# A change to a kernel

A Trainium2 kernel in Tile for eight cores. Each change is traced through the code before it is run; then its result is given, and at the end why.

## The inputs

From the reference program:

~~~python
kernel_name = 'mk_adj_resnorm_d1_adj_r2_1f7e69'
_drawn_inputs = setup_float32
def setup_float32(seed: int=0):
    np.random.seed(seed)
    _w = jnp.asarray
    def _rec_inputs():
        import jax
        import jax.numpy as jnp
        _gk = jax.random.key(0)
        x = -0.0001071 + 1.001 * jax.random.normal(jax.random.fold_in(_gk, 1), (8, 1500, 64), jnp.float32)
        _w = (1.0 + jnp.arange(1500, dtype=jnp.float32)) ** (-0.5)
        _w = _w / _w.mean()
        _pij = jnp.clip(0.0106667 * _w[:, None] * _w[None, :], 0.0, 1.0)
        _a = jax.random.uniform(jax.random.fold_in(_gk, 2), (8, 1500, 1500)) < _pij
        _af = _a.astype(jnp.float32)
        adj = _af
        return (x, adj)
    x, adj = _rec_inputs()
    def _L0_gnn_setup():
        import jax, jax.numpy as jnp
        import numpy as np
        B, N, F = (2, 1500, 64)
        H, OUT, ATT = (4, 16, 16)
        DENSITY = 0.01
        key = jax.random.key(0)
        ks = jax.random.split(key, 6)
        h = jax.random.normal(ks[0], (B, N, F), dtype=jnp.float32)
        a = (jax.random.uniform(ks[1], (B, N, N)) < DENSITY).astype(jnp.float32)
        glorot = lambda k, shape: jax.random.uniform(k, shape, jnp.float32, -1.0, 1.0) * jnp.sqrt(6.0 / (shape[-2] + shape[-1]))
        kernel = glorot(ks[2], (H, F, OUT))
        attention_kernel = glorot(ks[3], (H, F, ATT))
        attention_kernel_2 = glorot(ks[4], (H, F, ATT))
        bias = jax.random.normal(ks[5], (1, 1, H, OUT), dtype=jnp.float32) * 0.01
        return {'h': h, 'a': a, 'kernel': kernel, 'attention_kernel': attention_kernel, 'attention_kernel_2': attention_kernel_2, 'bias': bias}
    _L0_gnn_all = _L0_gnn_setup()
    _L0_gnn_in = {k: v for k, v in _L0_gnn_all.items() if k in ('kernel', 'attention_kernel', 'attention_kernel_2', 'bias')}
    del _L0_gnn_all
    return {'x': x, 'adj': adj, 'L0_gnn_kernel': _L0_gnn_in['kernel'], 'L0_gnn_attention_kernel': _L0_gnn_in['attention_kernel'], 'L0_gnn_attention_kernel_2': _L0_gnn_in['attention_kernel_2'], 'L0_gnn_bias': _L0_gnn_in['bias']}
def setup_float32(seed=0):
    import zlib
    import numpy as np
    out = dict(_drawn_inputs(seed))
    spreads = {}
    factors = {'L0_gnn_bias': 7.56}
    for name, (base, spread) in spreads.items():
        noise = np.random.default_rng([zlib.crc32(name.encode()), seed]).standard_normal(out[name].shape)
        drawn = base * np.exp(spread * noise) if base else spread * noise
        out[name] = jnp.asarray(drawn.astype(out[name].dtype))
    for name, factor in factors.items():
        out[name] = (out[name] * factor).astype(out[name].dtype)
    return out
def setup_inputs():
    return {k: jnp.asarray(v).astype(jnp.bfloat16) for k, v in setup_float32(0).items()}
~~~

## The kernel

This version passes the check below.

~~~python
import concourse.bass as bass
import concourse.tile as tile
from concourse import mybir
F32 = mybir.dt.float32
BF16 = mybir.dt.bfloat16
ACTF = mybir.ActivationFunctionType
OP = mybir.AluOpType
AX = mybir.AxisListType
ET = mybir.EngineType
N = 1500
NT = 12
CH = [(0, 512), (512, 512), (1024, 476)]
MS = [min(128 * t, N - 128) for t in range(NT)]
PSC = 2.0 ** -11
ESC = 0.2 / PSC
def input_shard_spec():
    b = ("core_a", "core_b", "hbm")
    return {"x": (b, None, None), "adj": (b, None, None)}
def _units():
    pats = {
        0: [2, 2, "ft0", 2, 2, "fo1", 2, 2, "ft1", 2, 2, "fo2", 2, 2, "ft2", 2, 2, 2, "fs1", 2, 2, 2, "fs2",
            2, 2, 2, 1, 2, 2, 2, 1, 2],
        1: [2, 2, 1, 2, 2, 2, 1, 2, 2, 2, "T0", 2, 2, 2, 1, 2, 2, 2, 1, 2, 2, 2, 1, 2, 2, 2, 1, 2],
        2: [2, 2, 1, 2, 2, 2, 1, 2, 2, 2, "T1", 2, 2, 2, 1, 2, 2, 2, 1, 2, 2, 2, 1, 2, 2, 2, 1, 2],
    }
    units = []
    for c in range(3):
        heads = [(t, h) for t in range(NT) for h in (0, 2, 1, 3)]
        for it in pats[c]:
            if isinstance(it, int):
                take, heads = heads[:it], heads[it:]
                if take:
                    units.append(("H", c, take))
            elif it[0] == "T":
                units.append(("T", int(it[1])))
            else:
                units.append(("P", it[:2], int(it[2])))
        while heads:
            take, heads = heads[:2], heads[2:]
            units.append(("H", c, take))
    return units
def kernel(tc, ins, outs):
    nc = tc.nc
    x, adj = ins["x"], ins["adj"]
    kern, k1, k2, bias = (ins["L0_gnn_kernel"], ins["L0_gnn_attention_kernel"],
                          ins["L0_gnn_attention_kernel_2"], ins["L0_gnn_bias"])
    out = outs[0]
    with (
        tc.sbuf_pool(name="const", bufs=1) as cp,
        tc.sbuf_pool(name="work", bufs=3) as wp,
        tc.sbuf_pool(name="fin", bufs=2) as fp,
        tc.psum_pool(name="z2", bufs=3) as z2p,
        tc.psum_pool(name="z1", bufs=1) as z1p,
        tc.psum_pool(name="ap", bufs=1) as ap_,
        tc.manual_schedule(engines={ET.PE, ET.Activation, ET.DVE}),
    ):
        xn = cp.tile([128, 3, 4, 64], BF16, name="xn")
        ws = cp.tile([65, 4, 32], BF16, name="ws")
        wo = cp.tile([65, 4, 32], BF16, name="wo")
        wf = cp.tile([65, 4, 32], BF16, name="wf")
        nc.vector.memset(ws[:], 0.0)
        nc.vector.memset(wo[:], 0.0)
        nc.vector.memset(wf[:], 0.0)
        nc.sync.dma_start(out=xn[:, 0:2].rearrange("p c j f -> p c (j f)"),
                          in_=x[0, 0:1024, :].rearrange("(c p j) f -> p c (j f)", c=2, j=4))
        nc.sync.dma_start(out=wo[0:64, :, 0:16], in_=k2[:, :, :].rearrange("h f d -> f h d"))
        nc.sync.dma_start(out=ws[0:64, :, 0:16], in_=k1[:, :, :].rearrange("h f d -> f h d"))
        nc.sync.dma_start(out=xn[0:119, 2], in_=x[0, 1024:1500, :].rearrange("(p j) f -> p j f", j=4))
        nc.gpsimd.dma_start(out=wf[0:64, :, 0:16], in_=kern[:, :, :].rearrange("h f d -> f h d"))
        nc.gpsimd.dma_start(out=wf[64:65, :, 0:16], in_=bias[0, :, :, :])
        at = cp.tile([128, NT, 1504], BF16, name="at")
        atx = cp.tile([128, NT, 16], BF16, name="atx")
        first = [(0, 1), (1, 4), (4, 8), (8, 11)]
        rest = [(0, 4), (4, 8), (8, 11)]
        for ci, (n0, n1) in enumerate(((0, 512), (512, 1024), (1024, 1488))):
            for b0, b1 in (first if ci == 0 else rest):
                nc.sync.dma_start_transpose(out=at[:, b0:b1, n0:n1], in_=adj[0, n0:n1, 128 * b0:128 * b1])
            nc.sync.dma_start_transpose(out=at[:, 11:12, n0:n1], in_=adj[0, n0:n1, N - 128:N])
        nc.sync.dma_start_transpose(out=atx[:, 0:11, :], in_=adj[0, N - 16:N, 0:1408])
        nc.sync.dma_start_transpose(out=atx[:, 11:12, :], in_=adj[0, N - 16:N, N - 128:N])
        warm = cp.tile([128, 512], BF16, name="warm")
        nc.vector.memset(warm[:], 0.0)
        idb = cp.tile([128, 128], BF16, name="idb")
        nc.gpsimd.memset(idb[:], 0.0)
        nc.gpsimd.affine_select(out=idb[:], in_=idb[:], compare_op=OP.not_equal, fill=1.0, base=0,
                                pattern=[[-1, 128]], channel_multiplier=1)
        cc4 = cp.tile([128, 4], F32, name="cc4")
        nc.gpsimd.memset(cc4[:], 0.0)
        nc.gpsimd.affine_select(out=cc4[:], in_=cc4[:], compare_op=OP.not_equal, fill=-1.0625, base=-16,
                                pattern=[[-32, 4]], channel_multiplier=1)
        nc.gpsimd.tensor_copy(at[:, :, 1488:1500], atx[:, :, 4:16])
        ccol = cp.tile([128, 1], F32, name="ccol")
        nc.vector.reduce_sum(ccol[:], cc4[:], axis=AX.X)
        mask = [cp.tile([128, 1], F32, name=f"mask{i}") for i in range(2)]
        for i in range(2):
            for q in range(4):
                nc.vector.memset(mask[i][32 * q:32 * q + 32], 1.0 if q % 2 == i else 0.0)
        eshift = cp.tile([128, 1], F32, name="eshift")
        nc.vector.memset(eshift[:], ESC)
        epsc = cp.tile([128, 1], F32, name="epsc")
        nc.vector.memset(epsc[:], 1e-5)
        mhalf = cp.tile([128, 4], F32, name="mhalf")
        nc.vector.memset(mhalf[:], -0.5)
        nc.vector.memset(wo[64:65, :, 16:17], 1.0)
        nc.vector.memset(wf[64:65, :, 16:17], 1.0)
        xT = [cp.tile([65, 512], BF16, name=f"xT{c}") for c in range(3)]
        for c in range(3):
            nc.vector.memset(xT[c][64:65, :], 1.0)
        tb = cp.tile([65, 128], BF16, name="tb")
        fs1 = [cp.tile([128, 512], BF16, name=f"fs1{c}") for c in range(3)]
        fs2 = [cp.tile([128, 512], BF16, name=f"fs2{c}") for c in range(3)]
        fo = [[cp.tile([128, 512], BF16, name=f"fo{i}{c}") for c in range(3)] for i in range(2)]
        ft = [cp.tile([128, 4, 4, 32], BF16, name=f"ft{c}") for c in range(3)]
        res = [cp.tile([128, 4, 64], BF16, name=f"res{c}") for c in range(3)]
        nc.gpsimd.memset(res[2][:], 0.0)
        tl = cp.tile([128, 1], F32, name="tl")
        nc.scalar.activation(tl[:], epsc[:], ACTF.Exp, scale=-1.0)
        def flat(wt_):
            return wt_[:].rearrange("f h d -> f (h d)")
        wz = z2p.tile([128, 2, 512], F32, name="wz", tag="z2")
        def fill(n):
            for i in range(n):
                nc.tensor.matmul(wz[:, i % 2, :], lhsT=warm[:, 0:128], rhs=warm[:], start=True, stop=True)
        fill(6)
        pta = z1p.tile([64, 2, 128], BF16, name="pta", tag="z1")
        ptb = z2p.tile([64, 2, 128], BF16, name="ptb", tag="z2")
        pt12 = ap_.tile([64, 2, 4, 128], BF16, name="pt12", tag="agg")
        def trx(c, pt, js):
            w4 = CH[c][1] // 4
            for i, j in enumerate(js):
                nc.tensor.transpose(pt[:, i, 0:w4], xn[0:w4, c, j, :], idb[0:w4, 0:w4])
        def evx(eng, c, pt, js):
            w4 = CH[c][1] // 4
            o = xT[c][0:64, 0:4 * w4].rearrange("f (p j) -> f j p", j=4)[:, js[0]:js[-1] + 1]
            eng(o, pt[:, 0:len(js), 0:w4])
        def proj(dst, w_, c):
            w = CH[c][1]
            nc.tensor.matmul(dst[:, 0:w], lhsT=flat(w_), rhs=xT[c][:, 0:w], start=True, stop=True)
        def mkfs2(c):
            w = CH[c][1]
            nc.gpsimd.tensor_scalar(fs2[c][:, 0:w], fs1[c][:, 0:w], 0.25, ccol[:], OP.mult, OP.add)
        trx(0, pta, (0, 1))
        trx(0, ptb, (2, 3))
        trx(1, pt12[:, 0], range(4))
        evx(nc.vector.tensor_copy, 0, pta, (0, 1))
        evx(nc.scalar.copy, 0, ptb, (2, 3))
        pp0 = z2p.tile([128, 512], F32, name="pp0", tag="z2")
        pp1 = z1p.tile([128, 512], F32, name="pp1", tag="z1")
        proj(pp0, ws, 0)
        proj(pp1, wo, 0)
        trx(2, pt12[:, 1], range(4))
        nc.scalar.mul(fs1[0][:], pp0[:], PSC)
        nc.vector.tensor_scalar_mul(fo[0][0][:, 0:128], pp1[:, 0:128], mask[0][:])
        nc.vector.tensor_scalar_mul(fo[1][0][:, 0:128], pp1[:, 0:128], mask[1][:])
        mkfs2(0)
        def late0():
            nc.scalar.activation(fo[0][0][:, 128:512], pp1[:, 128:512], ACTF.Copy, scale=mask[0][:])
            nc.scalar.activation(fo[1][0][:, 128:512], pp1[:, 128:512], ACTF.Copy, scale=mask[1][:])
            evx(nc.scalar.copy, 1, pt12[:, 0], range(4))
            nc.vector.tensor_scalar_mul(tb[64:65, :], wf[64:65].rearrange("f h d -> f (h d)"), 1e-30)
        units = _units()
        U = len(units)
        s1 = [k for k, u in enumerate(units) if u[0] == "H" and len(u[2]) == 1]
        onact = set(s1[:-1])
        st = [dict() for _ in units]
        agg = [None] * 3
        asb = [None] * 3
        pending = []
        def mslice(t):
            if t < 11:
                return t // 4, 128 * (t % 4)
            return 2, MS[11] - 1024
        def emit_S(k):
            u = units[k]
            if u[0] == "H":
                _, c, hs = u
                w = CH[c][1]
                z = (z2p if len(hs) == 2 else z1p).tile([128, len(hs), 512], F32, name="z", tag=f"z{len(hs)}")
                st[k]["z"] = z
                for i, (t, h) in list(enumerate(hs)) * (3 if 1 < k < 14 else 2 if 1 < k < 28 else 1):
                    fc, o = mslice(t)
                    nc.tensor.matmul(z[:, i, 0:w], lhsT=fo[h % 2][fc][64 * (h // 2):64 * (h // 2) + 64, o:o + 128],
                                     rhs=fs1[c][64 * (h // 2):64 * (h // 2) + 64, 0:w], start=True, stop=True)
            elif u[0] == "P":
                z = z1p.tile([128, 512], F32, name="pz", tag="z1")
                st[k]["z"] = z
                if u[1] == "ft":
                    g = u[2]
                    for q in range(4):
                        fc, o = mslice(4 * g + q)
                        nc.tensor.matmul(z[:, 128 * q:128 * q + 128], lhsT=xT[fc][:, o:o + 128], rhs=flat(wf),
                                         start=True, stop=True)
                else:
                    proj(z, wo if u[1] == "fo" else ws, u[2])
            else:
                c = u[1]
                T = z1p.tile([128, 4, 4, 32], BF16, name="T", tag="z1")
                st[k]["z"] = T
                transT(c, T)
        def amask(k):
            _, c, hs = units[k]
            n0, w = CH[c]
            t0, t1 = hs[0][0], hs[-1][0]
            a = at[:, t0:t1 + 1, n0:n0 + w]
            if len(hs) == 2 and t0 == t1:
                a = a.broadcast_to((128, 2, w))
            return a
        def emit_relu(k):
            _, c, hs = units[k]
            w = CH[c][1]
            z = st[k]["z"]
            if k in onact:
                nc.scalar.activation(z[:, :, 0:w], z[:, :, 0:w], ACTF.Relu)
            else:
                nc.vector.scalar_tensor_tensor(z[:, :, 0:w], z[:, :, 0:w], 0.0, amask(k), OP.max, OP.add)
        def emit_S2(k):
            _, c, hs = units[k]
            w = CH[c][1]
            z = st[k]["z"]
            for i, (t, h) in enumerate(hs):
                fc, o = mslice(t)
                nc.tensor.matmul(z[:, i, 0:w], lhsT=fo[h % 2][fc][64 * (h // 2):64 * (h // 2) + 64, o:o + 128],
                                 rhs=fs2[c][64 * (h // 2):64 * (h // 2) + 64, 0:w], start=False, stop=True, skip_group_check=True)
        def emit_exp(k):
            _, c, hs = units[k]
            w = CH[c][1]
            z = st[k]["z"]
            L = len(hs)
            wt = wp.tile([128, L, 512], BF16, name="wt", tag=f"wt{L}", bufs=12 if L == 2 else 5)
            if k in onact:
                w0 = wp.tile([128, L, 512], BF16, name="w0", tag="w0", bufs=2)
                nc.scalar.activation(w0[:, :, 0:w], z[:, :, 0:w], ACTF.Exp, scale=ESC, bias=eshift[:])
                nc.gpsimd.tensor_tensor(wt[:, :, 0:w], w0[:, :, 0:w], amask(k), OP.mult)
            else:
                nc.scalar.activation(wt[:, :, 0:w], z[:, :, 0:w], ACTF.Exp, scale=ESC)
            st[k]["wt"] = wt
            for i, (t, h) in enumerate(hs):
                pending.append((k, c, t, h, wt[:, i, 0:w]))
        def emit_G(item):
            k, c, t, h, wv = item
            w = CH[c][1]
            if agg[c] is None:
                agg[c] = ap_.tile([128, 512], F32, name="agg", tag="agg")
                nc.tensor.matmul(agg[c][:, 0:w], lhsT=tb[64:65, :], rhs=xT[c][64:65, 0:w], start=True, stop=False,
                                 skip_group_check=True)
            if t == 11:
                lhsT = ft[2][:, 3, h, :]
            else:
                lhsT = ft[t // 4][:, t % 4, h, :]
            nc.tensor.matmul(agg[c][32 * h:32 * h + 32, 0:w], lhsT=lhsT, rhs=wv, start=False,
                             stop=(t == NT - 1), skip_group_check=True)
        def emit_asb(c):
            w = CH[c][1]
            asb[c] = fp.tile([128, 512], BF16, name="asb")
            nc.vector.tensor_copy(asb[c][:, 0:w], agg[c][:, 0:w])
        def transT(c, T):
            n0, w = CH[c]
            for j in range(4):
                nc.tensor.transpose(T[0:w // 4, j].rearrange("p h d -> p (h d)"),
                                    asb[c][:, 0:w].rearrange("q (p j) -> q j p", j=4)[:, j, :], idb[:])
        fin = {}
        def fin_start(c, T):
            P = CH[c][1] // 4
            f = fin[c] = dict(T=T, P=P)
            f["rc"] = fp.tile([128, 16, 1], F32, name="rc")
            f["y"] = fp.tile([128, 4, 64], F32, name="y")
            f["bs"] = fp.tile([128, 4, 6], F32, name="bs")
            f["mv"] = fp.tile([128, 4, 2], F32, name="mv")
            f["rs"] = fp.tile([128, 4], F32, name="rs")
        def fin_rc(c):
            f = fin[c]
            P = f["P"]
            f["Tm"] = f["T"][0:P].rearrange("p j h d -> p (j h) d")
            nc.vector.reciprocal(f["rc"][0:P], f["Tm"][:, :, 16:17])
        def fin_y(c, eng):
            f = fin[c]
            P, y = f["P"], f["y"]
            yv = y[0:P].rearrange("p j (h d) -> p (j h) d", h=4)
            nc.vector.scalar_tensor_tensor(yv, f["Tm"][:, :, 0:16], 0.0, f["rc"][0:P].broadcast_to((P, 16, 16)),
                                           OP.max, OP.mult)
            eng.tensor_tensor(y[0:P], y[0:P], xn[0:P, c], OP.add)
        def fin_stats(c):
            f = fin[c]
            P = f["P"]
            for j in range(4):
                nc.vector.bn_stats(f["bs"][0:P, j], f["y"][0:P, j])
            for j in range(4):
                nc.vector.bn_aggr(f["mv"][0:P, j], f["bs"][0:P, j])
        def fin_out(c, eng):
            f = fin[c]
            P, y, mv, rs = f["P"], f["y"], f["mv"], f["rs"]
            if c < 2:
                nc.gpsimd.tensor_tensor(rs[0:P], mv[0:P, :, 1], epsc[0:P].broadcast_to((P, 4)), OP.add)
                nc.gpsimd.tensor_tensor(rs[0:P], rs[0:P], mhalf[0:P], OP.pow)
            else:
                nc.scalar.activation(rs[0:P], mv[0:P, :, 1], ACTF.Sqrt, bias=epsc[0:P])
            eng.tensor_tensor(y[0:P], y[0:P], mv[0:P, :, 0:1].broadcast_to((P, 4, 64)), OP.subtract)
            if c == 2:
                nc.vector.reciprocal(rs[0:P], rs[0:P])
            eng.tensor_tensor(res[c][0:P], y[0:P], rs[0:P].rearrange("p (j o) -> p j o", o=1).broadcast_to((P, 4, 64)),
                              OP.mult)
        every = [cp.tile([128, 8, 256], BF16, name=f"every{c}") for c in range(3)]
        def exchange(c):
            n0, w = CH[c]
            with tc.collective(replica_groups=[list(range(8))], shared_outs=[every[c][:]], sems=1) as cc:
                (recv,) = cc.sems
                inc = cc.remote_dma_broadcast_einops(every[c][:], res[c][:].rearrange("p j d -> p (j d)"),
                                                     remote_sem=recv, repeat="R p f -> S p R f")
                cc.wait_inc(recv, inc, acquire=[every[c][:]])
            nc.sync.dma_start(out=out[:, n0:n0 + w, :].rearrange("b (p j) d -> p b (j d)", j=4),
                              in_=every[c][0:w // 4])
        last = {c: max(k for k, u in enumerate(units) if u[0] == "H" and u[1] == c) for c in range(3)}
        flushed = -1
        stage = {}
        heldS = []
        def is_z1(k):
            return units[k][0] != "H" or len(units[k][2]) == 1
        def is_act(k):
            return 0 <= k < U and k in onact
        emit_S(0)
        emit_S(1)
        emit_S(2)
        late0()
        for k in range(U + 6):
            kind = units[k][0] if k < U else None
            if kind == "H" and k not in onact:
                emit_relu(k)
            if k in stage:
                stage[k]()
            for c in range(3):
                if flushed >= c and asb[c] is None:
                    if k >= last[c] + 4:
                        emit_asb(c)
            if kind == "H":
                if not is_act(k):
                    emit_S2(k)
                    emit_exp(k)
            elif kind == "P":
                _, what, c = units[k]
                z = st[k]["z"]
                if what == "ft":
                    nc.scalar.copy(ft[c][:].rearrange("p t h d -> p (t h d)"), z[:])
                    if c == 0:
                        evx(nc.vector.tensor_copy, 2, pt12[:, 1], range(4))
                    if c == 2:
                        nc.gpsimd.memset(ft[2][0:36, 3], 0.0)
                else:
                    w = CH[c][1]
                    if what == "fo":
                        nc.scalar.activation(fo[0][c][:, 0:w], z[:, 0:w], ACTF.Copy, scale=mask[0][:])
                        nc.scalar.activation(fo[1][c][:, 0:w], z[:, 0:w], ACTF.Copy, scale=mask[1][:])
                    else:
                        nc.scalar.mul(fs1[c][:, 0:w], z[:, 0:w], PSC)
                        mkfs2(c)
            elif kind == "T":
                c = units[k][1]
                fin_start(c, st[k]["z"])
                fin_rc(c)
                stage[k + 1] = lambda c=c: fin_y(c, nc.gpsimd)
                stage[k + 3] = lambda c=c: fin_stats(c)
                stage[k + 4] = lambda c=c: (fin_out(c, nc.gpsimd), exchange(c))
            if is_act(k + 1):
                emit_relu(k + 1)
            while heldS:
                emit_S(heldS.pop())
            if is_act(k - 1):
                emit_S2(k - 1)
                emit_exp(k - 1)
            if k == last[2]:
                nc.scalar.activation(tl[:], eshift[:], ACTF.Sqrt)
            if k + 3 < U and not is_z1(k + 3):
                if is_act(k):
                    heldS.append(k + 3)
                else:
                    emit_S(k + 3)
            if 2 < k + 2 < U and is_z1(k + 2):
                emit_S(k + 2)
            def ready(it):
                lag = 3 if it[0] in onact else 2
                c = it[1]
                return it[0] + lag <= k and (c == 0 or asb[c - 1] is not None)
            if k + 1 >= U or is_z1(k + 1) or any(last[c] + 3 <= k <= last[c] + 4 for c in range(3)):
                while pending and ready(pending[0]):
                    c = pending[0][1]
                    emit_G(pending.pop(0))
                    if not any(it[1] == c for it in pending) and k >= last[c] + 2:
                        flushed = c
        if asb[2] is None:
            emit_asb(2)
        T = z1p.tile([128, 4, 4, 32], BF16, name="T", tag="z1")
        transT(2, T)
        fin_start(2, T)
        fin_rc(2)
        fin_y(2, nc.vector)
        fin_stats(2)
        fin_out(2, nc.vector)
        exchange(2)
~~~

## The check

Each version is built for the chip and then run in the instruction-level simulator with its race detector on. The run must end, and the outputs must be finite and agree with the reference within bounds. A version can fail by a data race, a semaphore race, a deadlock, NaN or inf, wrong values, a read of memory that it has not written, or a refusal by the build. The simulator fills memory that was never written with NaN and refuses most reads of bytes that still belong to an earlier tile. Tile gives a tile its slot at its first write; tiles of one tag take their slots in the order in which the code first writes them, while other ready work may be reordered; a deadlock over slots is found when the kernel is built.

## Change 1, to the kernel above

~~~diff
--- before.py
+++ after.py
@@ -9,7 +9,9 @@
 ET = mybir.EngineType
 N = 1500
 NT = 12
-CH = [(0, 512), (512, 512), (1024, 476)]
+CH = [(0, 464, 4), (464, 464, 4), (928, 444, 4), (1372, 128, 1)]
+NC_ = len(CH)
+MCH = [(0, 512), (512, 512), (1024, 476)]
 MS = [min(128 * t, N - 128) for t in range(NT)]
 PSC = 2.0 ** -11
 ESC = 0.2 / PSC
@@ -18,26 +20,25 @@
     return {"x": (b, None, None), "adj": (b, None, None)}
 def _units():
     pats = {
-        0: [2, 2, "ft0", 2, 2, "fo1", 2, 2, "ft1", 2, 2, "fo2", 2, 2, "ft2", 2, 2, 2, "fs1", 2, 2, 2, "fs2",
-            2, 2, 2, 1, 2, 2, 2, 1, 2],
-        1: [2, 2, 1, 2, 2, 2, 1, 2, 2, 2, "T0", 2, 2, 2, 1, 2, 2, 2, 1, 2, 2, 2, 1, 2, 2, 2, 1, 2],
-        2: [2, 2, 1, 2, 2, 2, 1, 2, 2, 2, "T1", 2, 2, 2, 1, 2, 2, 2, 1, 2, 2, 2, 1, 2, 2, 2, 1, 2],
+        0: [2, 2, "ft0", 2, 2, "fo1", 2, 2, "ft1", 2, 2, "x3", 2, 2, "fo2", 2, 2, "ft2", 2, 2, "fs1", 2, 2, 2, "fs2",
+            2, 2, 2, "fs3", 2, 2, 2, 2],
+        1: [1, 2, 2, 2, 1, 2, 2, 2, "T0", 2, 2, 2, 1, 2, 2, 2, 1, 2, 2, 2, 1, 2, 2, 2, 1, 2, 2, 2],
+        2: [1, 2, 2, 2, 1, 2, 2, 2, "T1", 2, 2, 2, 1, 2, 2, 2, 1, 2, 2, 2, 1, 2, 2, 2, 1, 2, 2, 2],
+        3: [8, 8, 8, 8, "T2", 8, 8],
     }
     units = []
-    for c in range(3):
+    for c in range(NC_):
         heads = [(t, h) for t in range(NT) for h in (0, 2, 1, 3)]
         for it in pats[c]:
             if isinstance(it, int):
                 take, heads = heads[:it], heads[it:]
-                if take:
-                    units.append(("H", c, take))
+                assert len(take) == it, (c, it)
+                units.append(("H", c, take))
             elif it[0] == "T":
                 units.append(("T", int(it[1])))
             else:
-                units.append(("P", it[:2], int(it[2])))
-        while heads:
-            take, heads = heads[:2], heads[2:]
-            units.append(("H", c, take))
+                units.append(("P", it[:-1], int(it[-1])))
+        assert not heads, (c, len(heads))
     return units
 def kernel(tc, ins, outs):
     nc = tc.nc
@@ -54,25 +55,28 @@
         tc.psum_pool(name="ap", bufs=1) as ap_,
         tc.manual_schedule(engines={ET.PE, ET.Activation, ET.DVE}),
     ):
-        xn = cp.tile([128, 3, 4, 64], BF16, name="xn")
+        xa = cp.tile([128, 3, 4, 64], BF16, name="xa")
+        x3 = cp.tile([128, 1, 64], BF16, name="x3")
+        xn = [xa[:, 0], xa[:, 1], xa[:, 2], x3[:]]
         ws = cp.tile([65, 4, 32], BF16, name="ws")
         wo = cp.tile([65, 4, 32], BF16, name="wo")
         wf = cp.tile([65, 4, 32], BF16, name="wf")
         nc.vector.memset(ws[:], 0.0)
         nc.vector.memset(wo[:], 0.0)
         nc.vector.memset(wf[:], 0.0)
-        nc.sync.dma_start(out=xn[:, 0:2].rearrange("p c j f -> p c (j f)"),
-                          in_=x[0, 0:1024, :].rearrange("(c p j) f -> p c (j f)", c=2, j=4))
+        nc.sync.dma_start(out=xa[0:116, 0:2].rearrange("p c j f -> p c (j f)"),
+                          in_=x[0, 0:928, :].rearrange("(c p j) f -> p c (j f)", c=2, j=4))
         nc.sync.dma_start(out=wo[0:64, :, 0:16], in_=k2[:, :, :].rearrange("h f d -> f h d"))
         nc.sync.dma_start(out=ws[0:64, :, 0:16], in_=k1[:, :, :].rearrange("h f d -> f h d"))
-        nc.sync.dma_start(out=xn[0:119, 2], in_=x[0, 1024:1500, :].rearrange("(p j) f -> p j f", j=4))
+        nc.sync.dma_start(out=xa[0:111, 2], in_=x[0, 928:1372, :].rearrange("(p j) f -> p j f", j=4))
+        nc.gpsimd.dma_start(out=x3[:, 0], in_=x[0, 1372:1500, :])
         nc.gpsimd.dma_start(out=wf[0:64, :, 0:16], in_=kern[:, :, :].rearrange("h f d -> f h d"))
         nc.gpsimd.dma_start(out=wf[64:65, :, 0:16], in_=bias[0, :, :, :])
         at = cp.tile([128, NT, 1504], BF16, name="at")
         atx = cp.tile([128, NT, 16], BF16, name="atx")
         first = [(0, 1), (1, 4), (4, 8), (8, 11)]
         rest = [(0, 4), (4, 8), (8, 11)]
-        for ci, (n0, n1) in enumerate(((0, 512), (512, 1024), (1024, 1488))):
+        for ci, (n0, n1) in enumerate(((0, 464), (464, 928), (928, 1376), (1376, 1488))):
             for b0, b1 in (first if ci == 0 else rest):
                 nc.sync.dma_start_transpose(out=at[:, b0:b1, n0:n1], in_=adj[0, n0:n1, 128 * b0:128 * b1])
             nc.sync.dma_start_transpose(out=at[:, 11:12, n0:n1], in_=adj[0, n0:n1, N - 128:N])
@@ -88,7 +92,6 @@
         nc.gpsimd.memset(cc4[:], 0.0)
         nc.gpsimd.affine_select(out=cc4[:], in_=cc4[:], compare_op=OP.not_equal, fill=-1.0625, base=-16,
                                 pattern=[[-32, 4]], channel_multiplier=1)
-        nc.gpsimd.tensor_copy(at[:, :, 1488:1500], atx[:, :, 4:16])
         ccol = cp.tile([128, 1], F32, name="ccol")
         nc.vector.reduce_sum(ccol[:], cc4[:], axis=AX.X)
         mask = [cp.tile([128, 1], F32, name=f"mask{i}") for i in range(2)]
@@ -103,16 +106,18 @@
         nc.vector.memset(mhalf[:], -0.5)
         nc.vector.memset(wo[64:65, :, 16:17], 1.0)
         nc.vector.memset(wf[64:65, :, 16:17], 1.0)
-        xT = [cp.tile([65, 512], BF16, name=f"xT{c}") for c in range(3)]
-        for c in range(3):
-            nc.vector.memset(xT[c][64:65, :], 1.0)
+        xT = cp.tile([65, N], BF16, name="xT")
+        for n0, w in ((0, 464), (464, 560), (1024, 476)):
+            nc.vector.memset(xT[64:65, n0:n0 + w], 1.0)
         tb = cp.tile([65, 128], BF16, name="tb")
-        fs1 = [cp.tile([128, 512], BF16, name=f"fs1{c}") for c in range(3)]
-        fs2 = [cp.tile([128, 512], BF16, name=f"fs2{c}") for c in range(3)]
+        fs1 = [cp.tile([128, 512], BF16, name=f"fs1{c}") for c in range(NC_)]
+        fs2 = [cp.tile([128, 512], BF16, name=f"fs2{c}") for c in range(NC_)]
         fo = [[cp.tile([128, 512], BF16, name=f"fo{i}{c}") for c in range(3)] for i in range(2)]
         ft = [cp.tile([128, 4, 4, 32], BF16, name=f"ft{c}") for c in range(3)]
-        res = [cp.tile([128, 4, 64], BF16, name=f"res{c}") for c in range(3)]
-        nc.gpsimd.memset(res[2][:], 0.0)
+        res = [cp.tile([128, CH[c][2], 64], BF16, name=f"res{c}") for c in range(NC_)]
+        for c in range(3):
+            nc.gpsimd.memset(res[c][96:128], 0.0)
+        fox = [cp.tile([128, 512], BF16, name=f"fox{c}") for c in range(3)]
         tl = cp.tile([128, 1], F32, name="tl")
         nc.scalar.activation(tl[:], epsc[:], ACTF.Exp, scale=-1.0)
         def flat(wt_):
@@ -126,16 +131,15 @@
         ptb = z2p.tile([64, 2, 128], BF16, name="ptb", tag="z2")
         pt12 = ap_.tile([64, 2, 4, 128], BF16, name="pt12", tag="agg")
         def trx(c, pt, js):
-            w4 = CH[c][1] // 4
+            P = CH[c][1] // CH[c][2]
             for i, j in enumerate(js):
-                nc.tensor.transpose(pt[:, i, 0:w4], xn[0:w4, c, j, :], idb[0:w4, 0:w4])
+                nc.tensor.transpose(pt[:, i, 0:P], xn[c][0:P, j, :], idb[0:P, 0:P])
         def evx(eng, c, pt, js):
-            w4 = CH[c][1] // 4
-            o = xT[c][0:64, 0:4 * w4].rearrange("f (p j) -> f j p", j=4)[:, js[0]:js[-1] + 1]
-            eng(o, pt[:, 0:len(js), 0:w4])
-        def proj(dst, w_, c):
-            w = CH[c][1]
-            nc.tensor.matmul(dst[:, 0:w], lhsT=flat(w_), rhs=xT[c][:, 0:w], start=True, stop=True)
+            n0, w, J = CH[c]
+            o = xT[0:64, n0:n0 + w].rearrange("f (p j) -> f j p", j=J)[:, js[0]:js[-1] + 1]
+            eng(o, pt[:, 0:len(js), 0:w // J])
+        def proj(dst, w_, n0, w):
+            nc.tensor.matmul(dst[:, 0:w], lhsT=flat(w_), rhs=xT[:, n0:n0 + w], start=True, stop=True)
         def mkfs2(c):
             w = CH[c][1]
             nc.gpsimd.tensor_scalar(fs2[c][:, 0:w], fs1[c][:, 0:w], 0.25, ccol[:], OP.mult, OP.add)
@@ -146,60 +150,77 @@
         evx(nc.scalar.copy, 0, ptb, (2, 3))
         pp0 = z2p.tile([128, 512], F32, name="pp0", tag="z2")
         pp1 = z1p.tile([128, 512], F32, name="pp1", tag="z1")
-        proj(pp0, ws, 0)
-        proj(pp1, wo, 0)
+        proj(pp0, ws, 0, 464)
+        proj(pp1, wo, 0, 384)
         trx(2, pt12[:, 1], range(4))
-        nc.scalar.mul(fs1[0][:], pp0[:], PSC)
+        nc.scalar.mul(fs1[0][:, 0:464], pp0[:, 0:464], PSC)
         nc.vector.tensor_scalar_mul(fo[0][0][:, 0:128], pp1[:, 0:128], mask[0][:])
         nc.vector.tensor_scalar_mul(fo[1][0][:, 0:128], pp1[:, 0:128], mask[1][:])
         mkfs2(0)
         def late0():
+            evx(nc.scalar.copy, 1, pt12[:, 0], range(4))
+            proj(pp1[:, 384:512], wo, 384, 128)
             nc.scalar.activation(fo[0][0][:, 128:512], pp1[:, 128:512], ACTF.Copy, scale=mask[0][:])
             nc.scalar.activation(fo[1][0][:, 128:512], pp1[:, 128:512], ACTF.Copy, scale=mask[1][:])
-            evx(nc.scalar.copy, 1, pt12[:, 0], range(4))
             nc.vector.tensor_scalar_mul(tb[64:65, :], wf[64:65].rearrange("f h d -> f (h d)"), 1e-30)
         units = _units()
         U = len(units)
         s1 = [k for k, u in enumerate(units) if u[0] == "H" and len(u[2]) == 1]
-        onact = set(s1[:-1])
+        onact = set(s1)
         st = [dict() for _ in units]
-        agg = [None] * 3
-        asb = [None] * 3
+        agg = [None] * NC_
+        asb = [None] * NC_
         pending = []
         def mslice(t):
             if t < 11:
                 return t // 4, 128 * (t % 4)
             return 2, MS[11] - 1024
+        def slots(hs):
+            if len(hs) < 8:
+                return list(enumerate(hs))
+            t0 = hs[0][0]
+            return [(2 * h + t - t0, (t, h)) for t, h in hs]
+        def zt(L):
+            if L == 8:
+                return z2p.tile([128, 8, 128], F32, name="z", tag="z2")
+            return (z2p if L == 2 else z1p).tile([128, L, 512], F32, name="z", tag=f"z{L}")
         def emit_S(k):
             u = units[k]
             if u[0] == "H":
                 _, c, hs = u
                 w = CH[c][1]
-                z = (z2p if len(hs) == 2 else z1p).tile([128, len(hs), 512], F32, name="z", tag=f"z{len(hs)}")
+                z = zt(len(hs))
                 st[k]["z"] = z
-                for i, (t, h) in list(enumerate(hs)) * (3 if 1 < k < 14 else 2 if 1 < k < 28 else 1):
+                for i, (t, h) in slots(hs) * (3 if 1 < k < 6 else 2 if 1 < k < 12 else 1):
                     fc, o = mslice(t)
                     nc.tensor.matmul(z[:, i, 0:w], lhsT=fo[h % 2][fc][64 * (h // 2):64 * (h // 2) + 64, o:o + 128],
-                                     rhs=fs1[c][64 * (h // 2):64 * (h // 2) + 64, 0:w], start=True, stop=True)
+                                     rhs=fs1[c][64 * (h // 2):64 * (h // 2) + 64, 0:w],
+                                     start=len(hs) < 8 or i % 4 == 0, stop=len(hs) < 8, skip_group_check=True)
             elif u[0] == "P":
-                z = z1p.tile([128, 512], F32, name="pz", tag="z1")
-                st[k]["z"] = z
+                if u[1] != "x":
+                    z = z1p.tile([128, 512], F32, name="pz", tag="z1")
+                    st[k]["z"] = z
                 if u[1] == "ft":
                     g = u[2]
                     for q in range(4):
-                        fc, o = mslice(4 * g + q)
-                        nc.tensor.matmul(z[:, 128 * q:128 * q + 128], lhsT=xT[fc][:, o:o + 128], rhs=flat(wf),
+                        m0 = MS[4 * g + q]
+                        nc.tensor.matmul(z[:, 128 * q:128 * q + 128], lhsT=xT[:, m0:m0 + 128], rhs=flat(wf),
                                          start=True, stop=True)
+                elif u[1] == "x":
+                    z = st[k]["z"] = z1p.tile([64, 1, 128], BF16, name="pt3", tag="z1")
+                    trx(3, z, (0,))
+                elif u[1] == "fo":
+                    proj(z, wo, *MCH[u[2]])
                 else:
-                    proj(z, wo if u[1] == "fo" else ws, u[2])
+                    proj(z, ws, *CH[u[2]][:2])
             else:
                 c = u[1]
-                T = z1p.tile([128, 4, 4, 32], BF16, name="T", tag="z1")
+                T = z1p.tile([128, CH[c][2], 4, 32], BF16, name="T", tag="z1")
                 st[k]["z"] = T
                 transT(c, T)
         def amask(k):
             _, c, hs = units[k]
-            n0, w = CH[c]
+            n0, w, _ = CH[c]
             t0, t1 = hs[0][0], hs[-1][0]
             a = at[:, t0:t1 + 1, n0:n0 + w]
             if len(hs) == 2 and t0 == t1:
@@ -212,12 +233,20 @@
             if k in onact:
                 nc.scalar.activation(z[:, :, 0:w], z[:, :, 0:w], ACTF.Relu)
             else:
-                nc.vector.scalar_tensor_tensor(z[:, :, 0:w], z[:, :, 0:w], 0.0, amask(k), OP.max, OP.add)
+                L = len(hs)
+                if L == 8:
+                    zb = z[:].rearrange("p (h t) n -> p t h n", t=2)
+                    parts = [(zb[:, i], at[:, hs[0][0] + i:hs[0][0] + i + 1, CH[c][0]:CH[c][0] + w]
+                              .broadcast_to((128, 4, w))) for i in range(2)]
+                else:
+                    parts = [(z[:, :, 0:w], amask(k))]
+                for zv, am in parts:
+                    nc.vector.scalar_tensor_tensor(zv, zv, 0.0, am, OP.max, OP.add)
         def emit_S2(k):
             _, c, hs = units[k]
             w = CH[c][1]
             z = st[k]["z"]
-            for i, (t, h) in enumerate(hs):
+            for i, (t, h) in slots(hs):
                 fc, o = mslice(t)
                 nc.tensor.matmul(z[:, i, 0:w], lhsT=fo[h % 2][fc][64 * (h // 2):64 * (h // 2) + 64, o:o + 128],
                                  rhs=fs2[c][64 * (h // 2):64 * (h // 2) + 64, 0:w], start=False, stop=True, skip_group_check=True)
@@ -226,7 +255,7 @@
             w = CH[c][1]
             z = st[k]["z"]
             L = len(hs)
-            wt = wp.tile([128, L, 512], BF16, name="wt", tag=f"wt{L}", bufs=12 if L == 2 else 5)
+            wt = wp.tile([128, L, w if L == 8 else 512], BF16, name="wt", tag=f"wt{L}", bufs={1: 5, 2: 12, 8: 6}[L])
             if k in onact:
                 w0 = wp.tile([128, L, 512], BF16, name="w0", tag="w0", bufs=2)
                 nc.scalar.activation(w0[:, :, 0:w], z[:, :, 0:w], ACTF.Exp, scale=ESC, bias=eshift[:])
@@ -234,14 +263,14 @@
             else:
                 nc.scalar.activation(wt[:, :, 0:w], z[:, :, 0:w], ACTF.Exp, scale=ESC)
             st[k]["wt"] = wt
-            for i, (t, h) in enumerate(hs):
+            for i, (t, h) in slots(hs):
                 pending.append((k, c, t, h, wt[:, i, 0:w]))
         def emit_G(item):
             k, c, t, h, wv = item
             w = CH[c][1]
             if agg[c] is None:
                 agg[c] = ap_.tile([128, 512], F32, name="agg", tag="agg")
-                nc.tensor.matmul(agg[c][:, 0:w], lhsT=tb[64:65, :], rhs=xT[c][64:65, 0:w], start=True, stop=False,
+                nc.tensor.matmul(agg[c][:, 0:w], lhsT=tb[64:65, :], rhs=xT[64:65, CH[c][0]:CH[c][0] + w], start=True, stop=False,
                                  skip_group_check=True)
             if t == 11:
                 lhsT = ft[2][:, 3, h, :]
@@ -252,21 +281,21 @@
         def emit_asb(c):
             w = CH[c][1]
             asb[c] = fp.tile([128, 512], BF16, name="asb")
-            nc.vector.tensor_copy(asb[c][:, 0:w], agg[c][:, 0:w])
+            (nc.vector.tensor_copy if c == 3 else nc.scalar.copy)(asb[c][:, 0:w], agg[c][:, 0:w])
         def transT(c, T):
-            n0, w = CH[c]
-            for j in range(4):
-                nc.tensor.transpose(T[0:w // 4, j].rearrange("p h d -> p (h d)"),
-                                    asb[c][:, 0:w].rearrange("q (p j) -> q j p", j=4)[:, j, :], idb[:])
+            n0, w, J = CH[c]
+            for j in range(J):
+                nc.tensor.transpose(T[0:w // J, j].rearrange("p h d -> p (h d)"),
+                                    asb[c][:, 0:w].rearrange("q (p j) -> q j p", j=J)[:, j, :], idb[:])
         fin = {}
         def fin_start(c, T):
-            P = CH[c][1] // 4
-            f = fin[c] = dict(T=T, P=P)
-            f["rc"] = fp.tile([128, 16, 1], F32, name="rc")
-            f["y"] = fp.tile([128, 4, 64], F32, name="y")
-            f["bs"] = fp.tile([128, 4, 6], F32, name="bs")
-            f["mv"] = fp.tile([128, 4, 2], F32, name="mv")
-            f["rs"] = fp.tile([128, 4], F32, name="rs")
+            P, J = CH[c][1] // CH[c][2], CH[c][2]
+            f = fin[c] = dict(T=T, P=P, J=J)
+            f["rc"] = fp.tile([128, 4 * J, 1], F32, name="rc")
+            f["y"] = fp.tile([128, J, 64], F32, name="y")
+            f["bs"] = fp.tile([128, J, 6], F32, name="bs")
+            f["mv"] = fp.tile([128, J, 2], F32, name="mv")
+            f["rs"] = fp.tile([128, J], F32, name="rs")
         def fin_rc(c):
             f = fin[c]
             P = f["P"]
@@ -274,44 +303,44 @@
             nc.vector.reciprocal(f["rc"][0:P], f["Tm"][:, :, 16:17])
         def fin_y(c, eng):
             f = fin[c]
-            P, y = f["P"], f["y"]
+            P, y, J = f["P"], f["y"], f["J"]
             yv = y[0:P].rearrange("p j (h d) -> p (j h) d", h=4)
-            nc.vector.scalar_tensor_tensor(yv, f["Tm"][:, :, 0:16], 0.0, f["rc"][0:P].broadcast_to((P, 16, 16)),
+            nc.vector.scalar_tensor_tensor(yv, f["Tm"][:, :, 0:16], 0.0, f["rc"][0:P].broadcast_to((P, 4 * J, 16)),
                                            OP.max, OP.mult)
-            eng.tensor_tensor(y[0:P], y[0:P], xn[0:P, c], OP.add)
+            eng.tensor_tensor(y[0:P], y[0:P], xn[c][0:P], OP.add)
         def fin_stats(c):
             f = fin[c]
             P = f["P"]
-            for j in range(4):
+            for j in range(f["J"]):
                 nc.vector.bn_stats(f["bs"][0:P, j], f["y"][0:P, j])
-            for j in range(4):
+            for j in range(f["J"]):
                 nc.vector.bn_aggr(f["mv"][0:P, j], f["bs"][0:P, j])
         def fin_out(c, eng):
             f = fin[c]
-            P, y, mv, rs = f["P"], f["y"], f["mv"], f["rs"]
-            if c < 2:
-                nc.gpsimd.tensor_tensor(rs[0:P], mv[0:P, :, 1], epsc[0:P].broadcast_to((P, 4)), OP.add)
+            P, y, mv, rs, J = f["P"], f["y"], f["mv"], f["rs"], f["J"]
+            if c < 3:
+                nc.gpsimd.tensor_tensor(rs[0:P], mv[0:P, :, 1], epsc[0:P].broadcast_to((P, J)), OP.add)
                 nc.gpsimd.tensor_tensor(rs[0:P], rs[0:P], mhalf[0:P], OP.pow)
+                eng.tensor_tensor(y[0:P], y[0:P], mv[0:P, :, 0:1].broadcast_to((P, J, 64)), OP.subtract)
+                eng.tensor_tensor(res[c][0:P], y[0:P],
+                                  rs[0:P].rearrange("p (j o) -> p j o", o=1).broadcast_to((P, J, 64)), OP.mult)
             else:
                 nc.scalar.activation(rs[0:P], mv[0:P, :, 1], ACTF.Sqrt, bias=epsc[0:P])
-            eng.tensor_tensor(y[0:P], y[0:P], mv[0:P, :, 0:1].broadcast_to((P, 4, 64)), OP.subtract)
-            if c == 2:
                 nc.vector.reciprocal(rs[0:P], rs[0:P])
-            eng.tensor_tensor(res[c][0:P], y[0:P], rs[0:P].rearrange("p (j o) -> p j o", o=1).broadcast_to((P, 4, 64)),
-                              OP.mult)
-        every = [cp.tile([128, 8, 256], BF16, name=f"every{c}") for c in range(3)]
+                nc.vector.tensor_scalar(res[c][0:P, 0], y[0:P, 0], mv[0:P, 0, 0:1], rs[0:P], OP.subtract, OP.mult)
+        every = [cp.tile([128, 8, 64 * CH[c][2]], BF16, name=f"every{c}") for c in range(NC_)]
         def exchange(c):
-            n0, w = CH[c]
+            n0, w, J = CH[c]
             with tc.collective(replica_groups=[list(range(8))], shared_outs=[every[c][:]], sems=1) as cc:
                 (recv,) = cc.sems
                 inc = cc.remote_dma_broadcast_einops(every[c][:], res[c][:].rearrange("p j d -> p (j d)"),
                                                      remote_sem=recv, repeat="R p f -> S p R f")
                 cc.wait_inc(recv, inc, acquire=[every[c][:]])
-            nc.sync.dma_start(out=out[:, n0:n0 + w, :].rearrange("b (p j) d -> p b (j d)", j=4),
-                              in_=every[c][0:w // 4])
-        last = {c: max(k for k, u in enumerate(units) if u[0] == "H" and u[1] == c) for c in range(3)}
+            nc.sync.dma_start(out=out[:, n0:n0 + w, :].rearrange("b (p j) d -> p b (j d)", j=J),
+                              in_=every[c][0:w // J])
+        last = {c: max(k for k, u in enumerate(units) if u[0] == "H" and u[1] == c) for c in range(NC_)}
         flushed = -1
-        stage = {}
+        stage = {24: lambda: nc.gpsimd.tensor_copy(at[:, :, 1488:1500], atx[:, :, 4:16])}
         heldS = []
         def is_z1(k):
             return units[k][0] != "H" or len(units[k][2]) == 1
@@ -319,18 +348,14 @@
             return 0 <= k < U and k in onact
         emit_S(0)
         emit_S(1)
+        late0()
         emit_S(2)
-        late0()
         for k in range(U + 6):
             kind = units[k][0] if k < U else None
             if kind == "H" and k not in onact:
                 emit_relu(k)
             if k in stage:
                 stage[k]()
-            for c in range(3):
-                if flushed >= c and asb[c] is None:
-                    if k >= last[c] + 4:
-                        emit_asb(c)
             if kind == "H":
                 if not is_act(k):
                     emit_S2(k)
@@ -338,18 +363,22 @@
             elif kind == "P":
                 _, what, c = units[k]
                 z = st[k]["z"]
-                if what == "ft":
+                if what == "x":
+                    evx(nc.scalar.copy, 3, z, (0,))
+                elif what == "ft":
                     nc.scalar.copy(ft[c][:].rearrange("p t h d -> p (t h d)"), z[:])
                     if c == 0:
                         evx(nc.vector.tensor_copy, 2, pt12[:, 1], range(4))
                     if c == 2:
                         nc.gpsimd.memset(ft[2][0:36, 3], 0.0)
                 else:
-                    w = CH[c][1]
                     if what == "fo":
-                        nc.scalar.activation(fo[0][c][:, 0:w], z[:, 0:w], ACTF.Copy, scale=mask[0][:])
-                        nc.scalar.activation(fo[1][c][:, 0:w], z[:, 0:w], ACTF.Copy, scale=mask[1][:])
+                        w = MCH[c][1]
+                        nc.scalar.copy(fox[c][:, 0:w], z[:, 0:w])
+                        for i in range(2):
+                            nc.gpsimd.tensor_scalar(fo[i][c][:, 0:w], fox[c][:, 0:w], mask[i][:], None, OP.mult)
                     else:
+                        w = CH[c][1]
                         nc.scalar.mul(fs1[c][:, 0:w], z[:, 0:w], PSC)
                         mkfs2(c)
             elif kind == "T":
@@ -366,7 +395,10 @@
             if is_act(k - 1):
                 emit_S2(k - 1)
                 emit_exp(k - 1)
-            if k == last[2]:
+            for c in range(NC_):
+                if flushed >= c and asb[c] is None and k >= last[c] + 3:
+                    emit_asb(c)
+            if k == last[3]:
                 nc.scalar.activation(tl[:], eshift[:], ACTF.Sqrt)
             if k + 3 < U and not is_z1(k + 3):
                 if is_act(k):
@@ -379,19 +411,19 @@
                 lag = 3 if it[0] in onact else 2
                 c = it[1]
                 return it[0] + lag <= k and (c == 0 or asb[c - 1] is not None)
-            if k + 1 >= U or is_z1(k + 1) or any(last[c] + 3 <= k <= last[c] + 4 for c in range(3)):
+            if k + 1 >= U or is_z1(k + 1) or any(last[c] + 2 <= k <= last[c] + 3 for c in range(NC_)):
                 while pending and ready(pending[0]):
                     c = pending[0][1]
                     emit_G(pending.pop(0))
                     if not any(it[1] == c for it in pending) and k >= last[c] + 2:
                         flushed = c
-        if asb[2] is None:
-            emit_asb(2)
-        T = z1p.tile([128, 4, 4, 32], BF16, name="T", tag="z1")
-        transT(2, T)
-        fin_start(2, T)
-        fin_rc(2)
-        fin_y(2, nc.vector)
-        fin_stats(2)
-        fin_out(2, nc.vector)
-        exchange(2)
+        if asb[3] is None:
+            emit_asb(3)
+        T = z1p.tile([128, 1, 4, 32], BF16, name="T", tag="z1")
+        transT(3, T)
+        fin_start(3, T)
+        fin_rc(3)
+        fin_y(3, nc.vector)
+        fin_stats(3)
+        fin_out(3, nc.vector)
+        exchange(3)
~~~

### Trace

1. Diff, hunk by hunk.
- `CH` becomes four chunks (start, width, J): 464, 464, 444 and 128 columns. `MCH` keeps the 512-wide split for `fo`.
- `_units` gets new patterns, units `x3` and `fs3`, 8-head units and exact-count asserts.
- `xn` becomes a list of views over `xa` and the new `x3`. The x DMAs and adjacency transposes are re-cut.
- The `atx` copy moves to `stage[24]`.
- `xT` is one [65, 1500] tile. `fox` is new, and `res` is zeroed on rows 96:128.
- `trx`, `evx` and `proj` take new geometry. `late0` gains a projection and moves ahead of `emit_S(2)`.
- `onact` includes every single-head unit.
- 8-head PSUM tiles sit in tag z2, and `wt8` has 6 buffers.
- `emit_asb` moves later in the iteration, with threshold `last+3`; the flush window is now +2..+3.
- The fin functions, exchange and tail are re-indexed.

2. Unit counts. Pattern 0 has 24 twos, so 48 heads, and units 0..32: ft0=2, fo1=5, ft1=8, x3=11, fo2=14, ft2=17, fs1=20, fs2=24, fs3=28. Pattern 1 has six ones and 21 twos, so 48 heads, units 33..60, T0=41. Pattern 2 fills 61..88, T1=69. Pattern 3 fills 89..95, T2=93, six eights, so 48 heads. U=96, and the asserts hold. `it[:-1]` gives "ft", "x", "fs".

3. Are all `xT` columns written before they are read? The `evx` calls cover 0..463, 464..927 (in `late0`), 928..1371 (k=2) and 1372..1499 (k=11). Row 64 is set over 0..464, 464..1024 and 1024..1500. `proj(pp0, ws, 0, 464)` and `proj(pp1, wo, 0, 384)` stay inside chunk 0. `proj(pp1[:, 384:512], wo, 384, 128)` follows the chunk 1 copy. ft0 reads up to 511 in `emit_S(2)`, now after `late0`. fo1 (S at k=3) and ft1 (k=6) reach 1023, after k=2. fo2 (S at k=12) and ft2 (k=15) reach 1499, after k=11. fs3 is issued at k=26.

4. Does the second `start=True` projection into `pp1` destroy columns 0..383? The Trainium skill's PSUM page says the first matmul clears bits over the bank and leaves bytes alone. Nothing accumulates there, so the ScalarE reads of 128:512 get proper data. Same-bank accesses from two engines within the tensor are ordered by the framework.

5. Adjacency. The transposes have 464, 464, 448 and 112 rows, all multiples of 16. Byte starts are 0, 928, 1856 and 2752, all multiples of 32, and a slot row is 3008 = 94 × 32. Chunk 2 reads 928..1371, written by the third transpose. Chunk 3 reads 1372..1499: the third writes to 1375, the fourth to 1487, and `stage[24]` copies the rest. `atx` begins at row 1484, so column 4 is 1488. The first chunk 3 mask read comes at k=89, after that copy. No `stage[k+n]` key equals 24; the first is 42.

6. `fo` by GpSimd: `nc.scalar.copy(fox...)` leaves PSUM first, then `tensor_scalar` reads SBUF only, so the ban on GpSimd in PSUM is met. `fo[.][1]` is made at k=5 and first read by S(12) at k=9. `fo[.][2]` is made at k=14 and read by S(23) at k=20.

7. z1, one slot. x3's tile is copied out at k=11, and S(14) comes at k=12. Unit 28 is read at k=28 and S(33) comes at k=31. exp(33) comes at k=34 and S(37) at k=35. exp(37) comes at k=38 and transT(0) at k=39. T0 is read last by `fin_y` at k=42, and S(45) comes at k=43. exp(57) comes at k=58 and S(61) at k=59. exp(85) comes at k=86 and transT(2) at k=91. Each new first write follows its predecessor's last read.

8. z2, three slots of two banks. An 8-head tile is 8 × 128 × 4 = 4096 bytes, two banks, so PSUM stays at 6 + 1 + 1 = 8 banks. S(88), held behind unit 85, issues at k=86 before S(89). S(89) takes the slot of 86, whose exp was emitted earlier at k=86. S(94) at k=91 takes 90's slot, and S(95) at k=92 takes 91's. No cycle appears.

9. Bits and row tiles in 8-head tiles. Slot order is 0, 4, 2, 6, 1, 5, 3, 7. `start` holds on 0 and 4, the first in each bank, so later slots find clear bits and overwrite. `emit_S2` then adds to set bits. Could two row tiles meet in one bank? Slots 0..3 are heads 0 and 1 (rows 0..63), and 4..7 are heads 2 and 3 (rows 64..127), so each bank has one row tile. `stop=False` on S has no chip effect per the PSUM page; the group check is skipped.

10. Mask for 8 heads: `"p (h t) n -> p t h n"` with t=2 selects slots 2h+i, matching `2 * h + t - t0`. Mask block `hs[0][0] + i` is that tile's t. `wt[:, i]` goes with its own (t, h). In misaligned pairs such as (0,3),(1,0), `at[:, t0:t1+1]` supplies two blocks in order. The pair (0,2),(0,1) broadcasts.

11. Flush of chunk 0: last=32; k=32 pops up to unit 30, and k=34 pops 31 and 32 and sets `flushed`. `pending` then holds 34 before 33, since exp(33) follows exp(34). Does that block anything? At k=35 `asb[0]` is emitted, and at k=36 both are ready. The first G emits the start matmul into `agg[1]`, allocated after `asb[0]` read `agg[0]`, so head order is free.

12. Flush of chunk 1: last=60; k=62 pops 59 and 60, and `asb[1]` comes at k=63, before transT(1) at k=67. Chunk 2: last=88; G runs at k=84 and then k=90, leaving five `wt2` tiles (83, 84, 86, 87, 88) in between against 12. At k=91 `asb[2]` is emitted before `emit_S(93)`, which transposes it. This is the tightest ordering, and the placement of the loop ahead of `emit_S(k + 2)` closes it. Chunk 3 pops 89 at k=91, 90 at k=92, 91 and 92 at k=95, 94 at k=96 and 95 at k=97; `asb[3]` comes at k=98. Six `wt8` buffers hold six units.

13. Are ft and tb ready? The first G is at k=4. ft0 was copied at k=2, as was `pt12`'s last read, so `agg[0]` can take the ap slot. ft[2] is copied at k=17 and zeroed on the 36 duplicated rows, 1372..1407.

14. Fin and exchange. P is 116, 116, 111 and 128; `res` rows 96:128 were zeroed, so unused rows are written before broadcast. For c=3, `mv[0:P, 0, 0:1]` and `rs[0:P]` are both F32 [128, 1] scalars. The stages of T2 fall at 94, 96 and 97, inside the loop's 101. Output slices tile 0..1500 exactly. Remaining tile growth is a few KiB on a far smaller total than 208 KiB.

15. Weighing: no data race, slot cycle or unwritten read follows from the printed lines. Residual risk is an unseen builder check, such as on `None` as second scalar or on reading an unstopped group. The riskiest new access is the packed 8-head accumulation, closed by `start=len(hs) < 8 or i % 4 == 0` and the head-major slots. The forecast is a pass.

Verdict before the run: it passes the check (chance of passing: 83 in 100).

### Result

The version passed the check.

## Why change 1 passed

A near version deadlocked:

~~~text
concourse.bass_interp.DeadlockException: Deadlock detected!
Tile pz_259 (needed by I-260, InstMatmult from kernel.py::202) is waiting for a slot of tag 'z1' of pool 'z1' (bufs=1); all of that tag's slots are held by pp1_238.
If the tiles on a line above must be live at the same time, raise bufs= for their tag or give some of them another tag.
Core 0, ins I-261, InstMatmult from kernel.py::202 deadlocked waiting for instruction I-260, InstMatmult from kernel.py::202 to start in instruction I-261
Core 0, ins I-262, InstMatmult from kernel.py::202 deadlocked waiting for instruction I-261, InstMatmult from kernel.py::202 to start in instruction I-262
[cut]
~~~

From that version to this one (the hunks that bear on the fault; 7 others are left out):

~~~diff
--- before.py
+++ after.py
@@ -343,6 +349,6 @@
         emit_S(0)
         emit_S(1)
+        late0()
         emit_S(2)
-        late0()
         for k in range(U + 6):
             kind = units[k][0] if k < U else None
~~~

The fragile place is tag z1, which has one slot. `pp1` holds it until both `ACTF.Copy` reads in `late0()` are done. The changed `late0()` also puts a PE write there, `proj(pp1[:, 384:512], wo, 384, 128)`, and those reads need it. Unit 2 is `ft0`, whose `pz` takes the same slot.

PE order is kept by `tc.manual_schedule`. In the near version `emit_S(2)` came before `late0()`. The first `pz` matmul therefore waited for `pp1` to be released, while the projection that lets `pp1` finish stood behind it on PE. The message names this: `pz_259`, needed by I-260, waits on a slot held by `pp1_238`. I-261 and I-262, from the same source line, are likely further `ft0` matmuls queued behind it.

The passing version calls `late0()` first, so the last write and reads of `pp1` precede `pz`. The deciding rule comes from the message and the code: under a manual schedule, a one-slot tile must not be awaited ahead of the same engine's remaining work on its holder.

The kernel before the change also had `emit_S(2)` first. There `proj(pp1, wo, 0)` stood earlier and `late0()` held no PE instruction. The new order also puts the chunk 1 `evx` before `ft0` reads columns 464..511; that hazard alone was not run.

On a chip. No chip run of this version is shown, and a pass in the simulator leaves that open.

The trace in hindsight. Step 3 came nearest: it noted `emit_S(2)` "now after `late0`", but only for the columns of `xT`. The z1 handover from `pp1` to `ft0` was never examined; step 7 starts at x3, so its closing sentence holds but was not shown for that pair.

Step 14 is false: "Remaining tile growth is a few KiB". `wt8` alone adds 6 × 2048 = 12288 bytes per partition, `fox` 3072 and the fourth `fs1` and `fs2` 2048, together 17 KiB; the build accepted it.

Step 15's doubts about `None` as second scalar and the unstopped group are settled for the build and simulator. The one-row-tile-per-bank argument of step 9 rests on the code and the Trainium skill's PSUM page, not on the pass.

To carry over. When a change adds a PE write to a tile in a one-slot PSUM tag under a manual schedule, check that this write is emitted before the first matmul into the tag's next tile.
